# A change to a kernel

A Trainium2 kernel in raw Bass. Each change is traced through the code before it is run; then its result is given, and at the end why.

## The inputs

From the reference program:

~~~python
kernel_name = 'mk_cond_resid_d2_seqx_r8_0d1b16'
~~~

The reference program's inputs, by name, type and shape:

~~~text
x: float32 [8, 128, 512]
itok_Bx16_0_63: int32 [8, 16]
itok_B_207_1644: int32 [8]
itok_B_0_7: int32 [8]
L0_cond_Wq: float32 [4096, 512]
L0_cond_Wk: float32 [1024, 512]
L0_cond_Wv: float32 [1024, 512]
L0_cond_Wo: float32 [512, 4096]
L0_cond_q_norm_w: float32 [128]
L0_cond_k_norm_w: float32 [128]
L0_cond_k_cache: float32 [64, 32, 8, 128]
L0_cond_v_cache: float32 [64, 32, 8, 128]
L1_cond_W: float32 [512, 512]
L1_cond_Wr: float32 [8, 512]
L1_cond_A: float32 [8, 16, 512]
L1_cond_B: float32 [8, 512, 16]
~~~

## The kernel

This version passes the check below. Parts that the changes do not touch are left out, as marked.

~~~python
from contextlib import ExitStack
import numpy as np
import concourse.bass as bass
from concourse import mybir
F32 = mybir.dt.float32
F32R = mybir.dt.float32r
BF16 = mybir.dt.bfloat16
I32 = mybir.dt.int32
U32 = mybir.dt.uint32
ALU = mybir.AluOpType
ACT = mybir.ActivationFunctionType
AX_X = mybir.AxisListType.X
P = 128
B = 8
S = 128
HID = 512
D = 128
HALF = D // 2
HK = 8
REP = 4
PAGES, PSIZE, NPP = 64, 32, 16
L = PSIZE * NPP
KEYS = L + S
KT = KEYS // P
CT = L // P
KH = KEYS // 2
KC = HID // P
QW = REP * D
WW = QW + 2 * D
NH = REP + 1
G = HK * B
E, R = 8, 16
ER = E * R
WL = HID + ER + E
WLH = WL // 2
HB = B // 2
SCALE = 1.0 / float(np.sqrt(D))
NORM_EPS = 1e-6
MASKED = -1e30
LANG_BIAS = 5.0
LORA_SCALING = 32.0 / 16.0
THETA = 10000.0
C_INVF = 0
C_IDENT = C_INVF + HALF
C_EXPERT = C_IDENT + P
C_ROW = C_EXPERT + E
C_SLOT = C_ROW + 1
C_END = C_SLOT + 1
I_BLOCK = 0
I_LEN = I_BLOCK + B * CT
I_LANG = I_LEN + B
I_END = I_LANG + B
TWO_PI = 2.0 * np.pi
TWO_PI_A = round(TWO_PI * 2**12) / 2**12
TWO_PI_B = float(np.float32(TWO_PI - TWO_PI_A))
PI_BELOW = 3.1415925
BANKS = (("Q", "T0", "QT", "T3"), ("O", "Y", "TN"), ("T1", "KTC"), ("T2", "KV"))
NBANK = len(BANKS)
SPLITS = KC + 2
WP = KC * WW // B
WP1 = KC * WL // B
OP = REP * HID // B
MASK_AT = {1: [2, 3], 2: [4, 5], 3: [6, 7]}
W_AT = {2: [2], 3: [4], 4: [6]}
W_MID = {1: 0, 2: 1, 3: 3, 4: 5, 5: 7}
for n in range(B, HK * B):
    W_AT[n - 3] = [n]
WO_AT = {4: [0], 5: [1], 6: [3], 7: [5], 8: [7]}
WO_MID = {6: 2, 7: 4, 8: 6}
for n in range(B, (HK - 1) * B + 2):
    WO_AT[n + 1] = [n]
RING = 3
WARM = 20
TURN_X = {(B - 1, "QT"): 3, (B - 1, "KTC"): 4, (B - 1, "KTN"): 5}
SECOND = {(G - 2, "Q"): (0, 0), (G - 2, "KV"): (0, 1), (G - 1, "Q"): (1, 0), (G - 1, "KV"): (1, 1)}
def attention_lora(nc, xT, x, wqkv, wo, kv, normw, kpos, consts, ints, w1, wB, out):
    with ExitStack() as ctx:
        def sb(name, shape, dt=F32):
            return ctx.enter_context(nc.sbuf_tensor(name, shape, dt))
        def sem(name):
            return ctx.enter_context(nc.semaphore(name))
# ... lines 82 to 85 left out
        wo_hi, wo_lo = sb("wo_hi", [P, 2, REP * HID], F32R), sb("wo_lo", [P, 2, REP * HID], F32R)
        xsplit = nc.dram_tensor("xsplit", (B, P, 2, KC * S), F32).ap()
# ... lines 88 to 104 left out
        pt_hi, pt_lo = sb("pt_hi", [P, KT, REP, S], F32R), sb("pt_lo", [P, KT, REP, S], F32R)
# ... lines 106 to 132 left out
        def head_weights(h):
            return (w_hi[:, h % 2, :].rearrange("p (k n) -> p k n", k=KC),
                    w_lo[:, h % 2, :].rearrange("p (k n) -> p k n", k=KC))
        def split_cols(g):
            if 2 <= g < HB:
                return w_hi[:, 1, (g + 2) * KC * S:(g + 3) * KC * S], w_lo[:, 1, (g + 2) * KC * S:(g + 3) * KC * S]
            return xt_hi[:, g % 2, :], xt_lo[:, g % 2, :]
        def xt_tile(part, g, k):
            return split_cols(g)[part][:, k * S:(k + 1) * S]
        def final_x(b):
            if b < 2:
                return wo_hi[:, 0, (b + 1) * HID:(b + 2) * HID], wo_lo[:, 0, (b + 1) * HID:(b + 2) * HID]
            if b < 6:
                return w_hi[:, 1, b * KC * S:(b + 1) * KC * S], w_lo[:, 1, b * KC * S:(b + 1) * KC * S]
            return xt_hi[:, b % 2, :], xt_lo[:, b % 2, :]
        def w_piece(n):
            return slice(n % B * (WP if n < (HK - 1) * B else WP1), (n % B + 1) * (WP if n < (HK - 1) * B else WP1))
        def wo_piece(n):
            return slice(n % B * OP, (n % B + 1) * OP)
        def first_w(k):
            return (wr, u, rot, m2)[k][:].rearrange("p h d -> p (h d)")[:, 0:QW]
        first_kv = w_raw[:].rearrange("p r n -> p (r n)")[:, 0:KC * 2 * D].rearrange("p (k n) -> p k n", k=KC)
        first_wo = y[:, HB:B, :].rearrange("p b h -> p (b h)")
        ps_s = ctx.enter_context(nc.psum_tensor("ps_s", [P, 2, 2, 512], F32))
        ps_w = ctx.enter_context(nc.psum_tensor("ps_w", [P, NBANK, 512], F32))
        s_ints, s_cst, s_nw, s_kpos = sem("ints_landed"), sem("consts_landed"), sem("norms_landed"), sem("key_numbers_landed")
        s_xt = [sem(f"x_transposed{n}_of_a_half_landed") for n in range(HB)]
        s_y, s_out = [sem(f"x{n}_of_a_half_landed") for n in range(HB)], sem("out_stored")
# ... lines 161 to 169 left out
        pe_xt, pe_ar, pe_half, pe_ht, pe_out = sem("pe_xt"), sem("pe_ar"), sem("pe_half"), sem("pe_ht"), sem("pe_out")
# ... lines 171 to 176 left out
        d_qt, d_ktc, d_ktn, d_max, d_pt = sem("d_qt"), sem("d_ktc"), sem("d_ktn"), sem("d_max"), sem("d_pt")
        d_recip, d_olo, d_y = sem("d_recip"), sem("d_olo"), sem("d_y")
        d_base, d_gate, d_lg, d_gd, d_hg, d_ht, d_fin = sem("d_base"), sem("d_gate"), sem("d_lg"), sem("d_gd"), sem("d_hg"), sem("d_ht"), sem("d_fin")
# ... lines 180 to 183 left out
        def has(g):
            return 0 <= g < G
        def wait(eng, s, g, per=1, nth=None):
            count = g * per + (per if nth is None else nth)
            if g >= 0:
                eng.wait_ge(s, count)
        def wait_kv(eng, g):
            eng.wait_ge(s_kv[g % 2], 64 * (g // 2 + 1))
        def bank(unit):
            return ps_w[:, [unit in users for users in BANKS].index(True), :]
        def new_keys_bank():
            return ps_s[:, 1, 1, 512 - S:512]
        def queries_turned_bank(g):
            return bank("QT")
        def x_turned_bank(unit):
            return ps_s[:, 1, 1, :] if unit == "KTN" else bank(unit)
        def query_bank(g):
            return bank("O") if g in (1, 2) else bank("Q")
        def keys_values_bank(g):
            return bank("O") if g == 0 else bank("KV")
        def probs_bank(s, h):
            return bank("O") if (s, h) == (0, 2) else bank(f"T{h}")
        def new_probs_bank(s):
            return bank("KV") if s == 0 else bank("TN")
        FREES = {"O": (d_olo, 1, 1, -1), "T0": (d_pt, 5, 1, 0), "Q": (a_q, 1, 1, 2), "T1": (d_pt, 5, 2, 0),
                 "QT": (d_qt, 1, 1, 1), "KTC": (d_ktc, 1, 1, 1), "Y": (d_y, 1, 1, -1),
                 "T2": (d_pt, 5, 3, 0), "KV": (a_kv, 1, 1, 2), "T3": (d_pt, 5, 4, 0), "TN": (d_pt, 5, 5, 0)}
        def turned(s, unit):
            return TURN_X.get((s - (G - B), unit))
        def wait_bank(pe, s, unit):
            users = [users for users in BANKS if unit in users][0]
            n = users.index(unit)
            while True:
# ... lines 217 to 231 left out
                if has(s + off):
                    wait(pe, freed, s + off, per, nth)
                    return
        def three_passes(out_ap, pairs, start=True, stop=True, before=None):
            n = len(pairs)
            last = None
            for k, (a_hi, a_lo, b_hi, b_lo) in enumerate(pairs):
                if before is not None:
                    before(k)
                nc.tensor.matmul(out_ap, a_hi, b_hi, start=start and k == 0, stop=False)
                nc.tensor.matmul(out_ap, a_hi, b_lo, start=False, stop=False)
                last = nc.tensor.matmul(out_ap, a_lo, b_hi, start=False, stop=stop and k == n - 1)
            return last
        def final_turn_bank(c):
            return ps_s[:, 1, 0, :] if c < HB - 1 else ps_w[:, 2 + c % 2, :]
        def halves_bank(b, half):
            return bank("KV" if half else "Q") if b < 2 else ps_s[:, b % 2, half, :]
        def base_half(b, half):
            return (halves_bank(b, 1)[:, 0:HID - WLH], slice(WLH, HID)) if half else (halves_bank(b, 0)[:, 0:WLH], slice(0, WLH))
        def expert_bank(b):
            return halves_bank(b, 1)[:, HID - WLH:WLH]
        def result_bank(b):
            return (ps_w[:, 2, :], ps_w[:, 3, :], ps_w[:, 0, :], ps_s[:, 0, 1, :],
                    ps_w[:, 2, :], ps_w[:, 3, :], ps_s[:, 0, 0, :], ps_s[:, 1, 0, :])[b]
        kpos_stage = wo_raw[:].rearrange("p r n -> p (r n)")[:, 0:KEYS]
        def xt_stage(c):
            return by_chunk(y[:, c, :])
        def by_chunk(cols):
            return cols.rearrange("p (k s) -> p k s", k=KC)
        hflat = w_raw[:].rearrange("p r n -> p (r n)")[:, 0:B * ER]
        block = ctx.enter_context(nc.Block())
        @block.sync
        def _(sp):
            def x_transposed(c):
                if c >= HB:
                    sp.wait_ge(d_wolo, c - HB + 1)
                cols = slice(c % HB * S, (c % HB + 1) * S)
                sp.dma_start(xt_stage(c), xT[c // HB].rearrange("p (k n) -> p k n", k=KC)[:, :, cols]
                             ).then_inc(s_xt[c % HB], 16)
            def keep_x(c):
                sp.wait_ge(a_xhi, c + 1)
                sp.wait_ge(d_xlo, c + 1)
                for part in range(2):
                    sp.dma_start(xsplit[c, :, part, :], split_cols(c)[part].bitcast(F32)).then_inc(s_xkept[c % 2], 16)
            def fetch_x(g):
                sp.wait_ge(pe_kv, g - 1)
                if g < B + 2:
                    sp.wait_ge(s_xkept[g % 2], 32 * (B // 2))
                sp.dma_start(xt_hi[:, g % 2, :].bitcast(F32), xsplit[g % B, :, 0, :]).then_inc(s_xback[g % 2], 16)
                sp.wait_ge(pe_s, 4 * (g - 3) + 2)
                sp.dma_start(xt_lo[:, g % 2, :].bitcast(F32), xsplit[g % B, :, 1, :]).then_inc(s_xback[g % 2], 16)
            def natural_x(half):
                sp.wait_ge(d_xlo, (half + 1) * HB)
                for j in range(HB):
                    sp.dma_start(y[:, half * HB + j, :], x[half * HB + j]).then_inc(s_y[j], 16)
            def w_load(n):
                sp.wait_ge(d_wlo, SPLITS + max(0, n - RING + 1))
                src = wqkv[n // B + 1] if n < (HK - 1) * B else w1
                c = w_piece(n)
                sp.dma_start(w_raw[:, n % RING, 0:c.stop - c.start], src[:, c]).then_inc(s_wraw[n % RING], 16)
            def wo_load(n):
                if n == 0:
                    sp.wait_ge(d_mask, B)
                if n >= RING:
                    sp.wait_ge(d_wolo, REP + n - RING + 1)
                src = wo[n // B + 1] if n < (HK - 1) * B else wB
                sp.dma_start(wo_raw[:, n % RING, :], src[:, wo_piece(n)]).then_inc(s_woraw[n % RING], 16)
            def first_queries(k):
                sp.dma_start(first_w(k), w0[:, k, 0:QW]).then_inc(s_w0[k], 16)
            w0 = wqkv[0].rearrange("p (k n) -> p k n", k=KC)
            x_transposed(0)
            for c in range(2):
                k = slice(c * KC // 2, (c + 1) * KC // 2)
                sp.dma_start(first_kv[:, k, :], w0[:, k, QW:WW]).then_inc(s_w0kv[c], 16)
            for k in range(KC):
                first_queries(k)
            x_transposed(1)
            sp.dma_start(nw[:].rearrange("p h d -> p (h d)"), normw[:, :]).then_inc(s_nw, 16)
            wait_kv(sp, 0)
            x_transposed(2)
            sp.dma_start(kpos_stage, kpos[:, :]).then_inc(s_kpos, 16)
            x_transposed(3)
            sp.dma_start(first_wo, wo[0]).then_inc(s_wo0, 16)
            keep_x(0)
            keep_x(1)
            for s in range(G):
                if s == 0:
                    keep_x(2)
                    keep_x(3)
                    natural_x(0)
                if s > B:
                    wait(sp, pe_s, s, 4, 3)
                if s + 1 in W_MID:
                    w_load(W_MID[s + 1])
                for n in W_AT.get(s + 1, ()):
                    w_load(n)
                if s == 0:
                    x_transposed(HB)
                elif s == 1:
                    for c in range(HB + 1, B):
                        x_transposed(c)
                if HB <= s + 3 < B:
                    keep_x(s + 3)
                if s == HB:
                    natural_x(1)
                if s > B:
                    wait(sp, pe_t, s, 4, 2)
                if s + 1 in WO_MID:
                    wo_load(WO_MID[s + 1])
                for n in WO_AT.get(s + 1, ()):
                    wo_load(n)
                if B <= s + 4 < G:
                    fetch_x(s + 4)
            for b in range(B):
                sp.wait_ge(d_fin, b + 1)
                sp.dma_start(out[b], y[:, b, :]).then_inc(s_out, 16)
            sp.wait_ge(s_out, 16 * B)
        @block.gpsimd
        def _(pool):
            nc.gpsimd.memset(mhalf[:], -0.5).then_inc(p_init, 1)
            nc.gpsimd.memset(top[:], 0.0).then_inc(p_init, 1)
            def gather(g):
                pool.wait_ge(d_rows, 1)
                nc.gpsimd.tensor_scalar(rows[:, g % B, :], rows[:, g % B, :], float(PAGES * PSIZE), None,
                                        ALU.add).then_inc(p_rows, 1)
            def gather_dma(g):
                wait(pool, p_rows, g)
                wait(pool, pe_ktc, g - 2)
                wait(pool, p_v, g - 2, 2)
                for t in range(CT):
                    pool.indirect_dma_start(kv_raw[:, g % 2, t, :], None, kv[:, :],
                                            bass.IndirectOffsetOnAxis(rows[:, g % B, t:t + 1], 0)
                                            ).then_inc(s_kv[g % 2], 16)
            def inverse_norms(g):
                wait(pool, d_ss, g)
                if g == 1:
                    pool.wait_ge(a_scaled, 2)
                    pool.wait_ge(d_scaled, NH - 2)
                nc.gpsimd.tensor_scalar(meansq[:], sumsq[:], 1.0 / D, NORM_EPS, ALU.mult, ALU.add).then_inc(p_ms, 1)
                wait(pool, p_ms, g - 1)
                nc.gpsimd.tensor_tensor(rstd[:], meansq[:], mhalf[:], ALU.pow).then_inc(p_rstd, 1)
            def times_cosine(g):
                wait(pool, d_u, g)
                wait(pool, pe_ktn, g - 1)
                nc.gpsimd.tensor_tensor(rot[:].rearrange("p h (t d) -> p (h t) d", t=2),
                                        u[:].rearrange("p h (t d) -> p (h t) d", t=2),
                                        cos[:, g % B, :].unsqueeze(1).to_broadcast([P, 2 * NH, HALF]),
                                        ALU.mult).then_inc(p_m1, 1)
            def step(s):
                g1 = s + 1
                if has(g1):
# ... lines 383 to 390 left out
                    for a, c in ((0, HALF), (HALF, 0)):
                        nc.gpsimd.tensor_tensor(rot[:, :, a:a + HALF], rot[:, :, a:a + HALF],
                                                m2[:, :, c:c + HALF], ALU.add).then_inc(p_rot, 1)
                if has(s):
                    cached, new = kv_raw[:, s % 2, :, D:2 * D], raw[:, s % 2, QW + D:WW]
# ... lines 396 to 414 left out
        def _(act):
            def split_x(c):
                act.wait_ge(s_xt[c % HB], 16 * (c // HB + 1))
                if c >= HB:
                    wait(act, pe_kv, c - 2)
                    act.wait_ge(s_xkept[c % 2], 32 * (c // 2))
                nc.scalar.activation(by_chunk(split_cols(c)[0]), xt_stage(c), ACT.Copy).then_inc(a_xhi, 1)
# ... lines 422 to 434 left out
            def wo_split(n):
                h = n // B + 1
                if n % B == 0:
                    wait(act, pe_y, B * (h - 1) - 1)
                act.wait_ge(s_woraw[n % RING], 16 * (n // RING + 1))
                nc.scalar.activation(wo_hi[:, h % 2, wo_piece(n)], wo_raw[:, n % RING, :], ACT.Copy).then_inc(a_wohi, 1)
            def first_wo_split(h):
                if h == 0:
                    act.wait_ge(s_wo0, 16)
                c = slice(h * HID, (h + 1) * HID)
                nc.scalar.activation(wo_hi[:, 0, c], first_wo[:, c], ACT.Copy).then_inc(a_wohi, 1)
            def expert_products(b):
                act.wait_ge(pe_ar, b + 1)
                act.wait_ge(d_lg, b + 1)
                if b == 0:
                    act.wait_ge(d_wlo, SPLITS + HK * B)
                if b < 2:
                    act.wait_ge(d_base, 2 * b + 2)
                elif b < B - 2:
                    act.wait_ge(d_base, 2 * b + 1)
                nc.scalar.activation(hflat[:, b * ER:(b + 1) * ER], expert_bank(b)[:, 0:ER], ACT.Copy).then_inc(a_h, 1)
            def sines():
                act.wait_ge(d_ang, 1)
                ang = ps[:, 0, 0:B * HALF].rearrange("p (b d) -> p b d", b=B)
                nc.scalar.activation(sin[:, :, 0:HALF], ang, ACT.Sin).then_inc(a_sincos, 1)
            def minus_sines():
                act.wait_ge(a_sincos, 1)
                nc.scalar.activation(sin[:, :, HALF:D], sin[:, :, 0:HALF], ACT.Copy, scale=-1.0).then_inc(a_sincos, 1)
            def cosines():
                act.wait_ge(d_ang, 2)
                absang = ps[:, 1, 0:B * HALF].rearrange("p (b d) -> p b d", b=B)
                nc.scalar.activation(cos[:], absang, ACT.Sin, bias=halfpi[:, 0:1], scale=-1.0).then_inc(a_sincos, 1)
            def turn_x(s, unit):
                c = turned(s, unit)
                if c is not None:
                    act.wait_ge(pe_xt, c + 1)
                    nc.scalar.activation(final_x(c)[0], x_turned_bank(unit), ACT.Copy).then_inc(a_xhi, 1)
            def final_turn(c):
                act.wait_ge(pe_xt, c + 1)
                if c == 0:
                    act.wait_ge(pe_y, G - B)
                elif c == 2:
                    act.wait_ge(pe_kv, G)
                nc.scalar.activation(final_x(c)[0], final_turn_bank(c), ACT.Copy).then_inc(a_xhi, 1)
            def queries(g):
                wait(act, pe_q, g)
                wait(act, d_u, g - 2)
                nc.scalar.activation(raw[:, g % 2, 0:QW], query_bank(g), ACT.Copy).then_inc(a_q, 1)
            def keys_values(g):
                wait(act, pe_kv, g)
                wait(act, p_v, g - 2, 2)
                nc.scalar.activation(raw[:, g % 2, QW:WW], keys_values_bank(g)[:, 0:2 * D], ACT.Copy).then_inc(a_kv, 1)
            def squares(g):
                wait(act, a_kv, g)
                wait(act, a_q, g)
                wait(act, d_m2, g - 1)
                wait(act, p_m1, g - 2)
                if g == 0:
                    act.wait_ge(d_wlo, SPLITS)
                elif g == 1:
                    act.wait_ge(d_cos, 1)
                nc.scalar.activation((wr if g == 0 else u)[:].rearrange("p h d -> p (h d)"), raw[:, g % 2, 0:QW + D],
                                     ACT.Square).then_inc(a_sq, 1)
            def turned_queries(g):
                wait(act, pe_qt, g)
                nc.scalar.activation(qt_hi[:], queries_turned_bank(g), ACT.Copy).then_inc(a_qt, 1)
            def cached_keys(g):
                wait(act, pe_ktc, g)
                nc.scalar.activation(kt_hi[:, 0:L], bank("KTC"), ACT.Copy).then_inc(a_ktc, 1)
            def new_keys(g):
                wait(act, pe_ktn, g)
                nc.scalar.activation(kt_hi[:, L:KEYS], new_keys_bank(), ACT.Copy).then_inc(a_ktn, 1)
            def exps(s, h):
                wait(act, d_max, s, 4, h + 1)
                nc.scalar.activation(ps[:, h, :], ps[:, h, :], ACT.Exp, bias=negmax[:, s % 2, h:h + 1], scale=-1.0,
                                     accum_out=rowsum[:, s % 2, h:h + 1]).then_inc(a_exp, 1)
            def norm(s, h):
                wait(act, d_recip, s, 4, h + 1)
                nc.scalar.activation(ps[:, h, :], ps[:, h, :], ACT.Copy, scale=recip[:, s % 2, h:h + 1]).then_inc(a_norm, 1)
            def probs(s, h):
                wait(act, pe_t, s, 4, h + 1)
                nc.scalar.activation(pt_hi[:, 0:CT, h, :], probs_bank(s, h).rearrange("p (t q) -> p t q", t=CT),
                                     ACT.Copy).then_inc(a_pt, 1)
            def new_probs(s):
                wait(act, pe_tn, s)
                nc.scalar.activation(pt_hi[:, CT, :, :].rearrange("p h q -> p (h q)"), new_probs_bank(s), ACT.Copy).then_inc(a_pt, 1)
            def values(s):
                wait_kv(act, s)
                wait(act, a_kv, s)
                wait(act, pe_o, s - 1)
                nc.scalar.activation(v_hi[:, 0:CT, :], kv_raw[:, s % 2, :, D:2 * D], ACT.Copy).then_inc(a_vhi, 1)
                nc.scalar.activation(v_hi[:, CT, :], raw[:, s % 2, QW + D:WW], ACT.Copy).then_inc(a_vhi, 1)
# ... lines 527 to 610 left out
            def first_kv_high(c):
                act.wait_ge(s_w0kv[c], 16)
                k = slice(c * KC // 2, (c + 1) * KC // 2)
                nc.scalar.activation(wh[:, k, QW:WW], first_kv[:, k, :], ACT.Copy).then_inc(a_whi, 1)
# ... lines 615 to 643 left out
            def second_expert(c):
                act.wait_ge(d_gd, c + 1)
                nc.scalar.activation(ge[:, c * HB:(c + 1) * HB], gd[:, c * HB:(c + 1) * HB], ACT.Exp).then_inc(a_ge, 1)
            def gated(c):
                act.wait_ge(pe_ht, c + 1)
                nc.scalar.activation(pt_hi[:, c, :, :].rearrange("p h q -> p (h q)"), ps_w[:, c, :], ACT.Copy).then_inc(a_ht, 1)
            expert_products(3)
            second_expert(0)
# ... lines 652 to 661 left out
        def _(dve):
            def low(out_ap, full, hi):
                return nc.vector.tensor_tensor(out_ap, full, hi.bitcast(F32), ALU.subtract)
            def w_split(n):
                dve.wait_ge(a_whi, SPLITS + n + 1)
                h, c = n // B + 1, w_piece(n)
                low(w_lo[:, h % 2, c], w_raw[:, n % RING, 0:c.stop - c.start], w_hi[:, h % 2, c]).then_inc(d_wlo, 1)
            def wo_split(n):
                dve.wait_ge(a_wohi, REP + n + 1)
                h, c = n // B + 1, wo_piece(n)
                low(wo_lo[:, h % 2, c], wo_raw[:, n % RING, :], wo_hi[:, h % 2, c]).then_inc(d_wolo, 1)
            def first_wo_split(h):
                dve.wait_ge(a_wohi, h + 1)
                c = slice(h * HID, (h + 1) * HID)
                low(wo_lo[:, 0, c], first_wo[:, c], wo_hi[:, 0, c]).then_inc(d_wolo, 1)
            def split_x(c):
                dve.wait_ge(a_xhi, c + 1)
                low(by_chunk(split_cols(c)[1]), xt_stage(c), by_chunk(split_cols(c)[0])).then_inc(d_xlo, 1)
            def masks(b0, b1):
                for b in range(b0, b1):
                    nc.vector.tensor_scalar(mask[:, b, :], kpos_stage, lenf[:, b:b + 1], MASKED, ALU.is_ge,
                                            ALU.mult).then_inc(d_mask, 1)
            def biases():
                for b in range(B):
                    nc.vector.tensor_scalar(lang_bias[:, b, :], cst[:, C_EXPERT:C_ROW], langf[:, b:b + 1], LANG_BIAS,
                                            ALU.is_equal, ALU.mult).then_inc(d_bias, 1)
            def biased(b):
                dve.wait_ge(pe_ar, b + 1)
                nc.vector.tensor_tensor(logits[:, b, :], expert_bank(b)[:, ER:ER + E], lang_bias[:, b, :],
                                        ALU.add).then_inc(d_lg, 1)
            def add_half(b, half):
                if half == 0 and b < 2:
                    dve.wait_ge(pe_half, b + 1)
                product, cols = base_half(b, half)
                nc.vector.tensor_tensor(y[:, b, cols], product, y[:, b, cols], ALU.add).then_inc(d_base, 1)
            def add_base(b):
                for half in (1, 0):
                    add_half(b, half)
            def final_turn(c):
                dve.wait_ge(a_xhi, B + c + 1)
                low(final_x(c)[1], final_turn_bank(c), final_x(c)[0]).then_inc(d_xlo, 1)
            def turn_x(s, unit):
                c = turned(s, unit)
                if c is not None:
                    dve.wait_ge(a_xhi, B + c + 1)
                    low(final_x(c)[1], x_turned_bank(unit), final_x(c)[0]).then_inc(d_xlo, 1)
            def sums_of_squares(g):
                wait(dve, a_sq, g)
                wait(dve, p_rstd, g - 1)
                nc.vector.tensor_reduce(sumsq[:], (wr if g == 0 else u)[:], AX_X, ALU.add).then_inc(d_ss, 1)
            def times_sine(g):
                wait(dve, d_u, g)
                if g == 0:
                    dve.wait_ge(a_sincos, 2)
                elif g == 1:
                    dve.wait_ge(d_rot, 2)
                wait(dve, p_rot, g - 2, 2)
                nc.vector.tensor_tensor(m2[:], u[:], sin[:, g % B, :].unsqueeze(1).to_broadcast([P, NH, D]),
                                        ALU.mult).then_inc(d_m2, 1)
            def turned_queries(g):
                wait(dve, a_qt, g)
                low(qt_lo[:], queries_turned_bank(g), qt_hi[:]).then_inc(d_qt, 1)
            def cached_keys(g):
                wait(dve, a_ktc, g)
                low(kt_lo[:, 0:L], bank("KTC"), kt_hi[:, 0:L]).then_inc(d_ktc, 1)
            def new_keys(g):
                wait(dve, a_ktn, g)
                low(kt_lo[:, L:KEYS], new_keys_bank(), kt_hi[:, L:KEYS]).then_inc(d_ktn, 1)
            def halves(keys):
                return keys.rearrange("p (c k) -> p c k", c=2)
            def rowmax(s, h):
                if s < B and h == 0:
                    dve.wait_ge(d_mask, s + 1)
                wait(dve, pe_s, s, 4, h + 1)
                wait(dve, pe_tn, s - 1)
                nc.vector.tensor_tensor_reduce(out=halves(ps[:, h, :]), in0=ps_s[:, h % 2, :, 0:KH], in1=halves(mask[:, s % B, :]),
                                               scale=-SCALE, scalar=3.0e38, op0=ALU.add, op1=ALU.min,
                                               accum_out=negmax[:, s % 2, h:h + 1]).then_inc(d_max, 1)
            def over_sum(s, h):
                wait(dve, a_exp, s, 4, h + 1)
                wait(dve, a_norm, s - 2, 4)
                nc.vector.reciprocal(recip[:, s % 2, h:h + 1], rowsum[:, s % 2, h:h + 1]).then_inc(d_recip, 1)
            def probs(s, h):
                wait(dve, a_pt, s, 5, h + 1)
                low(pt_lo[:, 0:CT, h, :], probs_bank(s, h).rearrange("p (t q) -> p t q", t=CT),
                    pt_hi[:, 0:CT, h, :]).then_inc(d_pt, 1)
            def new_probs(s):
                wait(dve, a_pt, s, 5)
                low(pt_lo[:, CT, :, :].rearrange("p h q -> p (h q)"), new_probs_bank(s),
                    pt_hi[:, CT, :, :].rearrange("p h q -> p (h q)")).then_inc(d_pt, 1)
            def normed(g):
                wait(dve, p_wr, g - 1)
                wait(dve, d_ss, g)
                nc.vector.tensor_tensor(u[:].rearrange("p h d -> p (h d)"), raw[:, g % 2, 0:QW + D],
                                        wr[:].rearrange("p h d -> p (h d)"), ALU.mult).then_inc(d_u, 1)
# ... lines 757 to 778 left out
            def step(s):
# ... lines 780 to 840 left out
                if has(s - 1):
                    wait(dve, pe_y, s - 1)
                    yb = y[:, (s - 1) % B, :]
                    nc.vector.tensor_tensor(yb, bank("Y"), yb, ALU.add).then_inc(d_y, 1)
                if has(g1):
                    turned_queries(g1)
# ... lines 847 to 867 left out
            def tab(ins):
                ins.then_inc(d_gate, 1)
                n_tab[0] += 1
                dve.wait_ge(d_gate, n_tab[0])
# ... lines 872 to 876 left out
            def first_w_low(k):
                dve.wait_ge(a_whi, 2 + k + 1)
                low(wl[:, k, 0:QW], first_w(k), wh[:, k, 0:QW]).then_inc(d_wlo, 1)
            def first_kv_low(c):
                dve.wait_ge(a_whi, c + 1)
                k = slice(c * KC // 2, (c + 1) * KC // 2)
                low(wl[:, k, QW:WW], first_kv[:, k, :], wh[:, k, QW:WW]).then_inc(d_wlo, 1)
            def largest(b):
                dve.wait_ge(d_lg, b + 1)
                nc.vector.max(out=top[:, b, 0:8], in_=logits[:, b, :]).then_inc(d_gate, 1)
                n_tab[0] += 1
            def gates(c):
                half = slice(c * HB, (c + 1) * HB)
                batches = range(c * HB, (c + 1) * HB)
                def first_index(n, values):
                    for b in batches:
                        nc.vector.max_index(out=topi[:, n, b, :], in_max=top[:, b, n:n + 8], in_values=values[:, b, :]).then_inc(d_gate, 1)
                    n_tab[0] += HB
                    dve.wait_ge(d_gate, n_tab[0])
                    tab(nc.vector.tensor_copy(topf[:, n, half].unsqueeze(2), topi[:, n, half, 0:1]))
                    tab(nc.vector.tensor_tensor(gate[:, n, half, :], cst[:, C_EXPERT:C_ROW].unsqueeze(1).to_broadcast([P, HB, E]),
                                                topf[:, n, half].unsqueeze(2).to_broadcast([P, HB, E]), ALU.is_equal))
# ... lines 899 to 901 left out
                tab(nc.vector.scalar_tensor_tensor(out=others[:, half, :], in0=gate[:, 0, half, :], scalar=MASKED, in1=logits[:, half, :],
                                                   op0=ALU.mult, op1=ALU.add))
                first_index(1, others)
                dve.wait_ge(a_ge, c + 1)
                tab(nc.vector.tensor_scalar(gs[:, half], ge[:, half], 1.0, None, ALU.add))
                tab(nc.vector.reciprocal(gd[:, half], gs[:, half]))
                tab(nc.vector.tensor_scalar(gw[:, 0, half], gd[:, half], LORA_SCALING, None, ALU.mult))
                tab(nc.vector.tensor_tensor(gw[:, 1, half], gw[:, 0, half], ge[:, half], ALU.mult))
                for n in range(2):
                    tab(nc.vector.tensor_tensor(gate[:, n, half, :], gate[:, n, half, :],
                                                gw[:, n, half].unsqueeze(2).to_broadcast([P, HB, E]), ALU.mult))
                tab(nc.vector.tensor_tensor(gate[:, 0, half, :], gate[:, 0, half, :], gate[:, 1, half, :], ALU.add))
                dve.wait_ge(a_h, (c + 1) * HB)
                hh = hflat[:, c * HB * ER:(c + 1) * HB * ER].rearrange("p (e r) -> p e r", r=R)
                nc.vector.tensor_tensor(hh, hh, gate[:, 0, half, :].rearrange("p b e -> p (b e)").unsqueeze(2).to_broadcast([P, HB * E, R]),
                                        ALU.mult).then_inc(d_hg, 1)
            def less_turns(part):
                tab(nc.vector.scalar_tensor_tensor(out=ang, in0=turns, scalar=-part, in1=ang, op0=ALU.mult, op1=ALU.add))
            tab(nc.vector.memset(halfpi[:], float(np.pi / 2)))
            dve.wait_ge(s_ints, 16)
# ... lines 922 to 924 left out
            dve.wait_ge(s_cst, 16)
            tab(nc.vector.tensor_scalar(blkf[:], blkf[:], float(PSIZE), cst[:, C_SLOT:C_SLOT + 1], ALU.mult, ALU.add))
            nc.vector.tensor_scalar(rows[:], blkf[:], -float(PAGES * PSIZE), None, ALU.add).then_inc(d_rows, 1)
            tab(nc.vector.tensor_scalar(pos[:], lenf[:], cst[:, C_ROW:C_ROW + 1], None, ALU.add))
            tab(nc.vector.tensor_tensor(ang, cst[:, C_INVF:C_INVF + HALF].unsqueeze(1).to_broadcast([P, B, HALF]),
                                        pos[:].unsqueeze(2).to_broadcast([P, B, HALF]), ALU.mult))
# ... lines 931 to 951 left out
            wait(dve, d_ss, 0)
            nc.vector.tensor_scalar(meansq[:], sumsq[:], 1.0 / D, NORM_EPS, ALU.mult, ALU.add).then_inc(d_ms, 1)
            times_sine(0)
            dve.wait_ge(a_sincos, 3)
# ... lines 956 to 959 left out
            for a, c in ((0, HALF), (HALF, 0)):
                nc.vector.tensor_tensor(rot[:, :, a:a + HALF], rot[:, :, a:a + HALF], m2[:, :, c:c + HALF], ALU.add).then_inc(d_rot, 1)
            dve.wait_ge(d_rot, 2)
            wait(dve, p_rstd, 0)
            for h in range(NH - 1, 1, -1):
                nc.vector.tensor_scalar(rot[:, h, :], rot[:, h, :], rstd[:, h:h + 1], None, ALU.mult).then_inc(d_scaled, 1)
            cached_keys(0)
            turned_queries(0)
            new_keys(0)
            sums_of_squares(1)
            split_x(2)
            dve.wait_ge(s_kpos, 16)
            masks(0, 1)
            first_step()
            for s in range(1, G + 1):
                step(s)
            def gated(c):
                dve.wait_ge(a_ht, c + 1)
                low(pt_lo[:, c, :, :].rearrange("p h q -> p (h q)"), ps_w[:, c, :],
                    pt_hi[:, c, :, :].rearrange("p h q -> p (h q)")).then_inc(d_ht, 1)
            def add_experts(b):
                dve.wait_ge(pe_out, b + 1)
                nc.vector.tensor_tensor(y[:, b, :], result_bank(b), y[:, b, :], ALU.add).then_inc(d_fin, 1)
            biased(5)
            add_base(5)
            largest(5)
            gated(0)
            final_turn(B - 1)
            for b in range(B - 2, B):
                biased(b)
                largest(b)
            gates(1)
            add_experts(0)
            add_experts(1)
            gated(1)
            for b in range(2, B):
                add_experts(b)
        @block.tensor
        def _(pe):
            def turn_x(s, unit):
                c = turned(s, unit)
                if c is None:
                    return
                wait(pe, d_y, G - B + c)
                if unit == "KTN":
                    wait(pe, d_max, s, 4)
                else:
                    wait_bank(pe, s, unit)
                for k in range(KC):
                    last = nc.tensor.transpose(x_turned_bank(unit)[:, k * S:(k + 1) * S], y[:, c, k * P:(k + 1) * P], ident)
                last.then_inc(pe_xt, 1)
            w1h = w_hi[:, 0, 0:KC * WL].rearrange("p (k n) -> p k n", k=KC)
            w1l = w_lo[:, 0, 0:KC * WL].rearrange("p (k n) -> p k n", k=KC)
            def x_tiles(b, c0, c1):
                x_hi, x_lo = final_x(b)
                return [(x_hi[:, k * S:(k + 1) * S], x_lo[:, k * S:(k + 1) * S], w1h[:, k, c0:c1], w1l[:, k, c0:c1])
                        for k in range(KC)]
            def final_turn(c, ready):
                wait(pe, d_y, G - B + c)
                pe.wait_ge(*ready)
                for k in range(KC):
                    last = nc.tensor.transpose(final_turn_bank(c)[:, k * S:(k + 1) * S], y[:, c, k * P:(k + 1) * P], ident)
                last.then_inc(pe_xt, 1)
            def half_layer(s, unit):
                if (s, unit) not in SECOND:
                    return
                b, half = SECOND[s, unit]
                pe.wait_ge(d_wlo, SPLITS + HK * B)
                pe.wait_ge(d_xlo, B + b + 1)
                wait_bank(pe, s, unit)
                three_passes(halves_bank(b, half)[:, 0:WLH], x_tiles(b, half * WLH, (half + 1) * WLH)
                             ).then_inc(pe_ar if half else pe_half, 1)
            def free_second_layer(b):
                pe.wait_ge(d_xlo, B + (6 if b == HB - 1 else b + 1))
                if b < HB:
                    pe.wait_ge(d_max, 4 * G - 1 + b % 2)
                else:
                    pe.wait_ge(a_h, b - 1)
                    pe.wait_ge(d_base, 2 * (b - 1))
            def second_layer(b):
                free_second_layer(b)
                for k, (a_hi, a_lo, b_hi, b_lo) in enumerate(x_tiles(b, 0, WL)):
                    for n, (a, w) in enumerate(((a_hi, b_hi), (a_hi, b_lo), (a_lo, b_hi))):
                        for half in range(2):
                            last = nc.tensor.matmul(halves_bank(b, half)[:, 0:WLH], a, w[:, half * WLH:(half + 1) * WLH],
                                                    start=k == 0 and n == 0, stop=k == KC - 1 and n == 2)
                last.then_inc(pe_ar, 1)
            def experts_alone(b):
                free_second_layer(b)
                three_passes(expert_bank(b), x_tiles(b, HID, WL)).then_inc(pe_ar, 1)
            def project_queries(g):
                if g < B:
                    pe.wait_ge(d_xlo, g + 1)
                else:
                    pe.wait_ge(s_xback[g % 2], 32 * ((g - B) // 2 + 1))
                    if g % B == 0:
                        pe.wait_ge(d_wlo, SPLITS + g)
                if g == 1:
                    wait(pe, a_kv, 0)
                elif g == 2:
                    wait(pe, a_q, 1)
                elif g > 2:
                    wait_bank(pe, g - 2, "Q")
                def weights_split(k):
                    if g == 0:
                        pe.wait_ge(d_wlo, 2 + k + 1)
                    elif g == 2 and k == KC // 2:
                        turn_probs(0, 1)
                wh, wl = head_weights(g // B)
                three_passes(query_bank(g), [(xt_tile(0, g, k), xt_tile(1, g, k), wh[:, k, 0:QW], wl[:, k, 0:QW])
                                         for k in range(KC)], before=weights_split).then_inc(pe_q, 1)
            def turn_new_keys(g):
                nc.tensor.transpose(new_keys_bank(), rot[:, REP, :], ident).then_inc(pe_ktn, 1)
            def project_keys_values(g):
                if g == 2:
                    wait(pe, a_kv, 1)
                elif g > 2:
                    wait_bank(pe, g - 2, "KV")
                def between(k):
                    if g == 0:
                        pe.wait_ge(d_wlo, k // 2 + 1)
                wh, wl = head_weights(g // B)
                three_passes(keys_values_bank(g)[:, 0:2 * D], [(xt_tile(0, g, k), xt_tile(1, g, k), wh[:, k, QW:WW], wl[:, k, QW:WW])
                                                      for k in range(KC)], before=between).then_inc(pe_kv, 1)
            def turn_queries(g):
                if g == 0:
                    pe.wait_ge(a_scaled, 2)
                    pe.wait_ge(d_scaled, NH - 2)
                    wait(pe, a_q, 0)
                else:
                    wait(pe, p_rot, g - 1, 2)
                    wait_bank(pe, g - 1, "QT")
                for h in range(REP):
                    last = nc.tensor.transpose(queries_turned_bank(g)[:, h * S:(h + 1) * S], rot[:, h, :], ident)
                last.then_inc(pe_qt, 1)
            def turn_cached_keys(g):
                wait_kv(pe, g)
                wait_bank(pe, g - 1, "KTC")
                for t in range(CT):
                    last = nc.tensor.transpose(bank("KTC")[:, t * P:(t + 1) * P], kv_raw[:, g % 2, t, 0:D], ident)
                last.then_inc(pe_ktc, 1)
# ... lines 1101 to 1113 left out
            def turn_probs(s, h):
                wait(pe, a_norm, s, 4, h + 1)
                if s > 0 or h == 3:
                    wait_bank(pe, s, f"T{h}")
                elif h == 2:
                    wait(pe, a_q, 2)
                for t in range(CT):
                    last = nc.tensor.transpose(probs_bank(s, h)[:, t * S:(t + 1) * S], ps[:, h, t * P:(t + 1) * P], ident)
                last.then_inc(pe_t, 1)
            def turn_new_probs(s):
                if s == 0:
                    wait(pe, a_kv, 2)
                else:
                    wait_bank(pe, s, "TN")
                for h in range(REP):
                    last = nc.tensor.transpose(new_probs_bank(s)[:, h * S:(h + 1) * S], ps[:, h, L:KEYS], ident)
                last.then_inc(pe_tn, 1)
            def first_step():
                for h in range(REP):
                    scores(0, h)
                project_keys_values(2)
                turn_probs(0, 0)
                project_queries(2)
                turn_queries(1)
                turn_cached_keys(1)
                turn_new_keys(1)
                turn_probs(0, 2)
                turn_probs(0, 3)
                turn_new_probs(0)
            def step(s):
# ... lines 1144 to 1152 left out
                if has(s):
                    scores(s, 2)
                if has(s) and s >= G - HB + 1:
                    final_turn(s - (G - HB + 1), (d_max, 4 * s + 2))
                if has(s - 1):
                    wait(pe, d_pt, s - 1, 5)
                    wait(pe, p_v, s - 1, 2)
                    wait_bank(pe, s, "O")
                    three_passes(bank("O"), [(v_hi[:, t, :], v_lo[:, t, :],
                                              pt_hi[:, t, :, :].rearrange("p h q -> p (h q)"),
                                              pt_lo[:, t, :, :].rearrange("p h q -> p (h q)")) for t in range(KT)]
                                 ).then_inc(pe_o, 1)
                if s == G:
                    second_layer(3)
                    final_turn(B - 2, (d_pt, 5 * G))
                    second_layer(4)
                if has(s) and s >= G - HB + 1:
                    pe.wait_ge(d_xlo, B + s - (G - HB + 1) + 1)
                if has(s):
# ... lines 1172 to 1175 left out
                if has(s - 1):
# ... lines 1177 to 1179 left out
                    def output_weights_split(h):
                        if s == 1:
                            pe.wait_ge(d_wolo, h + 1)
                        elif (s - 1) % B == 0 and h == 0:
                            pe.wait_ge(d_wolo, REP + s - 1)
                    three_passes(bank("Y"), [(o_hi[:, h * S:(h + 1) * S], o_lo[:, h * S:(h + 1) * S],
                                              wo_hi[:, side, h * HID:(h + 1) * HID], wo_lo[:, side, h * HID:(h + 1) * HID])
                                             for h in range(REP)], before=output_weights_split).then_inc(pe_y, 1)
                if has(g1):
# ... lines 1189 to 1199 left out
            pe.wait_ge(s_cst, 16)
            for _ in range(WARM):
                nc.tensor.transpose(ps_s[:, 0, 0, 0:P], ident, ident)
            pe.wait_ge(d_xlo, 1)
            project_keys_values(0)
            project_queries(0)
            project_queries(1)
            project_keys_values(1)
            turn_cached_keys(0)
            turn_queries(0)
            turn_new_keys(0)
            first_step()
            for s in range(1, G + 1):
                step(s)
            def turn_gated(c):
                pe.wait_ge(d_hg, c + 1)
                for j in range(HB):
                    b = c * HB + j
                    last = nc.tensor.transpose(ps_w[:, c, j * S:(j + 1) * S], hflat[:, b * ER:(b + 1) * ER], ident)
                last.then_inc(pe_ht, 1)
            def lora(b):
                c, j = b // HB, b % HB
                if j == 0:
                    pe.wait_ge(d_ht, c + 1)
                if b == 0:
                    pe.wait_ge(d_wolo, REP + (HK - 1) * B + 2)
                if b == 3:
                    pe.wait_ge(a_h, B - 1)
                if b in (4, 5):
                    pe.wait_ge(d_fin, b - 3)
                three_passes(result_bank(b), [(pt_hi[:, c, j, :], pt_lo[:, c, j, :], wo_hi[:, 0, 0:HID], wo_lo[:, 0, 0:HID])],
                             start=b < B - 2).then_inc(pe_out, 1)
            second_layer(5)
            pe.wait_ge(d_y, G)
            turn_gated(0)
            final_turn(B - 1, (d_pt, 5 * G))
            experts_alone(6)
            experts_alone(7)
            for b in range(HB):
                lora(b)
            three_passes(result_bank(6), x_tiles(6, 0, HID), stop=False)
            last_base = x_tiles(B - 1, 0, HID)
            three_passes(result_bank(B - 1), last_base[0:KC // 2], stop=False)
            turn_gated(1)
            three_passes(result_bank(B - 1), last_base[KC // 2:KC], start=False, stop=False)
            for b in range(HB, B):
                lora(b)
def kernel(**inputs):
    import concourse.bacc as _bacc
    from concourse.bass_utils import run_bass_kernel_spmd as _run
    a = {k: np.asarray(v) for k, v in inputs.items()}
    rows = np.arange(P)
    def tiles(m):
        return m.reshape(KC, P, -1).transpose(1, 0, 2).reshape(P, -1)
    x = a["x"]
    xT = x.transpose(2, 0, 1).reshape(KC, P, 2, B * S // 2).transpose(2, 1, 0, 3).reshape(2, P, -1)
    q, k, v = (a["L0_cond_" + n].T for n in ("Wq", "Wk", "Wv"))
    wqkv = np.stack([tiles(np.concatenate([q[:, h * QW:(h + 1) * QW], k[:, h * D:(h + 1) * D], v[:, h * D:(h + 1) * D]], 1))
                     for h in range(HK)])
    wo = a["L0_cond_Wo"].T.reshape(HK, REP, D, HID).transpose(0, 2, 1, 3).reshape(HK, P, -1)
    kv = np.concatenate([a["L0_cond_k_cache"], a["L0_cond_v_cache"]], -1).transpose(2, 0, 1, 3).reshape(HK * PAGES * PSIZE, 2 * D)
    normw = np.broadcast_to(np.concatenate([a["L0_cond_q_norm_w"]] * REP + [a["L0_cond_k_norm_w"]]), (P, NH * D))
    w1 = tiles(np.concatenate([a["L1_cond_W"].T, a["L1_cond_A"].reshape(ER, HID).T, a["L1_cond_Wr"].T], 1))
    wB = a["L1_cond_B"].transpose(0, 2, 1).reshape(ER, HID)
    consts = np.zeros((P, C_END), np.float32)
    consts[:, C_INVF:C_IDENT] = np.float32(1) / (THETA ** (np.arange(0, D, 2) / D)).astype(np.float32)
    consts[:, C_IDENT:C_EXPERT] = np.eye(P)
    consts[:, C_EXPERT:C_ROW] = np.arange(E)
    consts[:, C_ROW] = rows
    consts[:, C_SLOT] = rows % PSIZE
    kpos = np.empty((P, KEYS), np.float32)
    kpos[:, 0:L] = np.arange(L)
    kpos[:, L:KEYS] = -2.0**32
    ints = np.empty((P, I_END), np.int32)
    pages = a["itok_Bx16_0_63"].reshape(B, CT, P // PSIZE)[:, :, rows // PSIZE]
    ints[:, I_BLOCK:I_LEN] = pages.transpose(2, 0, 1).reshape(P, B * CT)
    ints[:, I_LEN:I_LANG] = a["itok_B_207_1644"]
    ints[:, I_LANG:I_END] = a["itok_B_0_7"]
    arrays = {"xT": xT, "x": x, "wqkv": wqkv, "wo": wo, "kv": kv, "normw": normw, "kpos": kpos, "consts": consts, "ints": ints,
              "w1": w1, "wB": wB}
    arrays = {n: np.ascontiguousarray(m) for n, m in arrays.items()}
    nc = _bacc.Bacc("TRN2", target_bir_lowering=False, num_devices=1)
    args = {n: nc.dram_tensor(n, m.shape, mybir.dt.from_np(m.dtype), kind="ExternalInput").ap() for n, m in arrays.items()}
    out = nc.dram_tensor("out", (B, S, HID), F32, kind="ExternalOutput").ap()
    attention_lora(nc, *args.values(), out)
    r = _run(nc, [arrays], core_ids=[0])
    return r.results[0]["out"]
~~~

## The check

Each version is built for the chip and then run in the instruction-level simulator with its race detector on. The run must end, and the outputs must be finite and agree with the reference within bounds. A version can fail by a data race, a semaphore race, a deadlock, NaN or inf, wrong values, a read of memory that it has not written, or a refusal by the build. The simulator fills memory that was never written with NaN and refuses most reads of bytes that still belong to an earlier tile. The race detector takes semaphore waits and drains, with what follows from them, as order. Queue order serves between TensorE's matmuls and transposes, except in the row-tile case below; on another engine it does not order a compute instruction's write after an earlier compute instruction's read, whatever the distance. It also counts as data races, when nothing orders them, two engines on one PSUM bank and 32-partition quadrant, reads included; two matmuls from different row tiles of one tiling mode into one bank and quadrant; and two Pool instructions in which different Q7 cores both read or both write the same 16 partitions, the cores being counted from each operand's start partition. A wait on an engine's compute instruction covers its earlier compute instructions. Most reads of SBUF or PSUM bytes last written under another tensor's name are refused, padding included.

## Change 1, to the kernel above

~~~diff
--- before.py
+++ after.py
@@ -342,10 +342,14 @@
                     wo_load(n)
                 if B <= s + 4 < G:
                     fetch_x(s + 4)
-            for b in range(B):
+            for b in range(B - 1):
                 sp.wait_ge(d_fin, b + 1)
                 sp.dma_start(out[b], y[:, b, :]).then_inc(s_out, 16)
-            sp.wait_ge(s_out, 16 * B)
+            for half in range(2):
+                cols = slice(half * HID // 2, (half + 1) * HID // 2)
+                sp.wait_ge(d_fin, B + half)
+                sp.dma_start(out[B - 1, :, cols], y[:, B - 1, cols]).then_inc(s_out, 16)
+            sp.wait_ge(s_out, 16 * (B + 1))
         @block.gpsimd
         def _(pool):
             nc.gpsimd.memset(mhalf[:], -0.5).then_inc(p_init, 1)
@@ -992,8 +996,12 @@
             add_experts(0)
             add_experts(1)
             gated(1)
-            for b in range(2, B):
+            for b in range(2, B - 1):
                 add_experts(b)
+            for half in range(2):
+                cols = slice(half * HID // 2, (half + 1) * HID // 2)
+                dve.wait_ge(pe_out, B + half)
+                nc.vector.tensor_tensor(y[:, B - 1, cols], result_bank(B - 1)[:, cols], y[:, B - 1, cols], ALU.add).then_inc(d_fin, 1)
         @block.tensor
         def _(pe):
             def turn_x(s, unit):
@@ -1039,6 +1047,8 @@
             def second_layer(b):
                 free_second_layer(b)
                 for k, (a_hi, a_lo, b_hi, b_lo) in enumerate(x_tiles(b, 0, WL)):
+                    if b == HB + 1 and k == KC // 2:
+                        final_turn(B - 1, (d_pt, 5 * G))
                     for n, (a, w) in enumerate(((a_hi, b_hi), (a_hi, b_lo), (a_lo, b_hi))):
                         for half in range(2):
                             last = nc.tensor.matmul(halves_bank(b, half)[:, 0:WLH], a, w[:, half * WLH:(half + 1) * WLH],
@@ -1230,20 +1240,20 @@
                 three_passes(result_bank(b), [(pt_hi[:, c, j, :], pt_lo[:, c, j, :], wo_hi[:, 0, 0:HID], wo_lo[:, 0, 0:HID])],
                              start=b < B - 2).then_inc(pe_out, 1)
             second_layer(5)
-            pe.wait_ge(d_y, G)
             turn_gated(0)
-            final_turn(B - 1, (d_pt, 5 * G))
             experts_alone(6)
             experts_alone(7)
             for b in range(HB):
                 lora(b)
             three_passes(result_bank(6), x_tiles(6, 0, HID), stop=False)
-            last_base = x_tiles(B - 1, 0, HID)
-            three_passes(result_bank(B - 1), last_base[0:KC // 2], stop=False)
             turn_gated(1)
-            three_passes(result_bank(B - 1), last_base[KC // 2:KC], start=False, stop=False)
-            for b in range(HB, B):
+            three_passes(result_bank(B - 1), x_tiles(B - 1, 0, HID), stop=False)
+            for b in range(HB, B - 1):
                 lora(b)
+            for half in range(2):
+                cols = slice(half * HID // 2, (half + 1) * HID // 2)
+                three_passes(result_bank(B - 1)[:, cols], [(pt_hi[:, 1, HB - 1, :], pt_lo[:, 1, HB - 1, :],
+                                                            wo_hi[:, 0, cols], wo_lo[:, 0, cols])], start=False, stop=half == 1).then_inc(pe_out, 1)
 def kernel(**inputs):
     import concourse.bacc as _bacc
     from concourse.bass_utils import run_bass_kernel_spmd as _run
~~~

### Trace

1. The diff by hunk.
- Sync: seven whole stores of `out[b]`, then two column halves of `out[B - 1]`, gated by `d_fin` 8 and 9. The last wait becomes `s_out` 144.
- Vector: `add_experts` for 2..6, then two halves for batch 7 that wait on `pe_out` 8 and 9, read `result_bank(7)[:, cols]` and write `y[:, 7, cols]`.
- `second_layer`: at `b == 5`, `k == 2`, calls `final_turn(7, ...)`, which writes `final_turn_bank(7)` and increments `pe_xt`.
- Tensor tail: drops `pe.wait_ge(d_y, G)` and the later `final_turn`; moves `turn_gated(1)` ahead of the whole base product of batch 7; splits the LoRA product of batch 7 into halves, each incrementing `pe_out`.

2. Store counts. Stores b = 0..6 give 7 * 16 = 112 on `s_out`, and two halves add 32, so 144 = 16 * 9 matches `16 * (B + 1)`. Only that full total is waited on, so which store supplies an increment does not matter. `d_fin` is raised by `add_experts` 0..6 (values 1..7) and by the halves (8, 9). Half 0 of the store waits for 8 and half 1 for 9. All `d_fin` increments come from the vector engine, and Vector is a strict FIFO in the Trainium skill's PSUM page. Closed.

3. Shapes. `out[B - 1, :, cols]` is 128 x 256, and `y[:, 7, cols]` is 128 x 256. Half 0 covers columns 0..255, half 1 covers 256..511. The two `y` halves are disjoint, so storing half 0 while Vector writes half 1 touches different bytes. Closed.

4. `pe_out` counts. `lora(0)`..`lora(3)` give 1..4, and `lora(4)`..`lora(6)` give 5..7. The two halves give 8 and 9. Vector waits 3..7 for batches 2..6, then `B + half` = 8, 9. The counts agree.

5. Moved `final_turn(7)`: which bank? `c < HB - 1` is false, so it is `ps_w[:, 2 + 7 % 2, :]` = `ps_w[:, 3, :]`. The open accumulation of `second_layer(5)` is in `halves_bank(5, half)` = `ps_s[:, 1, half, :]`. The transposes therefore clear no bits of that group.
Could bank 3 still have readers? Bank 3 holds T2, KV and `halves_bank(1, 1)`. `free_second_layer(5)` runs before the loop and waits `a_h` >= 4 and `d_base` >= 8; this covers `expert_products(1)` and both `add_half(1, 0)` and `add_half(1, 1)`. `expert_products` itself waits `d_lg`, so `biased(1)` is covered too. T2 is covered by `(d_pt, 5 * G)`.

6. Moved `final_turn(7)`: can it hang? It waits `d_y` at G - B + 7 + 1 = G and `d_pt` 5G. The `d_y` G increment comes in Vector's `step(G)`, after `pe_y` G, and the tensor engine issues that Y product in `step(G)`, before `second_layer(5)`. The first printed need of `pe_ar` 6 is `biased(5)`, after Vector's last `step`. Some Vector `step` lines are left out and are not guessed at. No printed line closes a cycle. `pe_xt` still reaches 8 only after `final_turn(6)` made it 7.

7. Removed `d_y` wait before `turn_gated(0)`: is its order lost? `second_layer(5)` now contains a wait for `d_y` G, on the same queue and earlier. `turn_gated(0)` writes `ps_w[:, 0]`, freed by `d_pt` 5G and `d_base` 8, both already waited. `ps_w[:, 1]`, for `turn_gated(1)`, held Y, whose reader is covered by `d_y` G. Closed.

8. Bank 3 after the turn. The next writer is `lora(1)`, with `result_bank(1)` = `ps_w[:, 3, :]`. Before it, `experts_alone(7)` waits `d_xlo` >= B + 8, which is Vector's `final_turn(7)`, which itself follows the scalar read through `a_xhi`. The bank is free.

9. `turn_gated(1)` moved earlier. It waits `d_hg` 2, made by `gates(1)`, which needs `a_h` 8 and the biased logits of 6 and 7. Their products `experts_alone(6)` and `experts_alone(7)` precede it on the queue, and Vector runs `gates(1)` before `add_experts(0)`. Lines of the scalar tail are left out; nothing printed makes `d_hg` 2 depend on the base product of batch 7.

10. Base product of batch 7 into `result_bank(7)` = `ps_s[:, 1, 0, :]`. The previous contents are `halves_bank(5, 0)`, read by `add_half(5, 0)`. `experts_alone(7)` waited `d_base` >= 12, which is all of batch 5. The first matmul starts the group over all 512 columns, and the rest accumulate. `lora(4)`, `lora(5)` and `lora(6)` go to `ps_w` 2, `ps_w` 3 and `ps_s[:, 0, 0]`, so that group stays intact. The halves have `start=False` and add to set bits in their own columns. The arithmetic is right: 256 columns each, with K = 128 rows of `pt_hi[:, 1, 3, :]`.

11. Split tail: is the read of half 0 ordered with the writes of half 1? The tensor engine issues three matmuls on `result_bank(B - 1)[:, 0:256]`, the last one raising `pe_out` to 8. It then issues three more on `result_bank(B - 1)[:, 256:512]`, with no wait in between: the loop holds only `three_passes(...)`, called without `before`.
Vector performs `dve.wait_ge(pe_out, B + half)` with 8, then reads `result_bank(B - 1)[:, cols]` for columns 0..255. That read comes after half 0 but has no edge to half 1, since `pe_out` 9 is only waited for afterwards. Nothing makes the tensor engine wait for `d_fin` 8.

12. Do disjoint columns save it? Both accesses are in `ps_s[:, 1, 0, :]`, one 512-column fp32 bank of 2 KiB, across all four quadrants. The Trainium skill's PSUM page says that a tensor write and a vector read on one bank and quadrant collide even at disjoint columns, that the hardware does not arbitrate, and that guarding must be by bank and quadrant. The check counts exactly this pair as a data race when unordered. The passing form raised `pe_out` once, after the whole bank was finished. Here the missing edge does not depend on hidden lines: after half 1 no tensor instruction remains, and before it no wait is printed.

13. Remaining places. Vector's two halves read PSUM as one input and `y` in SBUF as the other, so only one input is in PSUM. `stop=False` on half 0 can leave the group open at the read; the PSUM page says that the hardware allows a synchronised read of a partial sum, which does not settle what the simulator does. Half 1's read waits `pe_out` 9, after all writes.

14. Weighing. Counts, shapes, moved turns and freed banks all close on printed waits. The one open pair is Vector's half-0 read against the tensor engine's half-1 matmuls in bank `ps_s[:, 1, 0]`, unordered on every schedule. The forecast is a PSUM bank conflict reported as a data race.

Verdict before the run: it fails with a data race (chance of passing: 4 in 100).

### Result

The version failed with a data race.

~~~text
PsumBankConflict: PSUM bank conflict (core 0): DVE READ(ps_s) and the earlier PE WRITE(ps_s) both use PSUM bank 2, partitions 0-31, and nothing orders them: the earlier instruction is PE instruction #6935 and engine DVE is only synchronized with PE instructions through #6932.
Prior Instruction I-19229 :  PE Matmult out=[dt.float32@ps_s_set+1280:[[2048, 128], [1, 256]]] in=[dt.float32r@wo_hi_set+256:[[4096, 128], [1, 256]], dt.float32r@pt_lo_set+896:[[2560, 128], [1, 128]]] start_tensor_calc=False stop_tensor_calc=True tile_size=(128, 128) tile_position=(0, 0)  update:S[pe_out]++1
Current Instruction I-10421 : DVE TensorTensor wait:S[pe_out]>=8 out=[dt.float32@y_set+3584:[[4096, 128], [1, 256]]] in=[dt.float32@ps_s_set+1024:[[2048, 128], [1, 256]], dt.float32@y_set+3584:[[4096, 128], [1, 256]]] op=AluOpType.add  update:S[d_fin]++1
~~~

## Trying a fix

Steps 11 and 12 found this fault. In `ps_s` bank 2, DVE reads from offset 1024 once `pe_out` is 8, covering PE through #6932; half 1's last matmul, #6935, writes from offset 1280. The halves need separate banks to keep the overlap.

~~~diff
--- before.py
+++ after.py
@@ -1002,5 +1002,5 @@
                 cols = slice(half * HID // 2, (half + 1) * HID // 2)
                 dve.wait_ge(pe_out, B + half)
-                nc.vector.tensor_tensor(y[:, B - 1, cols], result_bank(B - 1)[:, cols], y[:, B - 1, cols], ALU.add).then_inc(d_fin, 1)
+                nc.vector.tensor_tensor(y[:, B - 1, cols], halves_bank(B - 1, half)[:, cols], y[:, B - 1, cols], ALU.add).then_inc(d_fin, 1)
         @block.tensor
         def _(pe):
@@ -1248,11 +1248,13 @@
             three_passes(result_bank(6), x_tiles(6, 0, HID), stop=False)
             turn_gated(1)
-            three_passes(result_bank(B - 1), x_tiles(B - 1, 0, HID), stop=False)
+            for half in range(2):
+                c0, c1 = half * HID // 2, (half + 1) * HID // 2
+                three_passes(halves_bank(B - 1, half)[:, c0:c1], x_tiles(B - 1, c0, c1), stop=False)
             for b in range(HB, B - 1):
                 lora(b)
             for half in range(2):
                 cols = slice(half * HID // 2, (half + 1) * HID // 2)
-                three_passes(result_bank(B - 1)[:, cols], [(pt_hi[:, 1, HB - 1, :], pt_lo[:, 1, HB - 1, :],
-                                                            wo_hi[:, 0, cols], wo_lo[:, 0, cols])], start=False, stop=half == 1).then_inc(pe_out, 1)
+                three_passes(halves_bank(B - 1, half)[:, cols], [(pt_hi[:, 1, HB - 1, :], pt_lo[:, 1, HB - 1, :],
+                                                            wo_hi[:, 0, cols], wo_lo[:, 0, cols])], start=False).then_inc(pe_out, 1)
 def kernel(**inputs):
     import concourse.bacc as _bacc
~~~

Half 0 stays in `ps_s[:, 1, 0, :]` and half 1 moves to `ps_s[:, 1, 1, :]`, so the early read and the later matmuls use different banks. The new bank last held `expert_bank(7)`; its readers precede `d_hg` 2, which `turn_gated(1)` awaits before the base product. Each half starts and ends its own group, and the counts stay. The remaining risk is a fault in the moved turns, hidden by left-out lines. Chance of passing: 91 in 100.

The patched version passed the check.

The run confirms, in the simulator, that the early read and half 1's writes need no order between them once they are in separate banks; the patched version was not run on a chip. The patch cures the fault and keeps both column halves, their stores and the moved turns. It gives up the single base product of batch 7: 12 matmuls of 512 columns become 24 of 256, and the result of batch 7 now takes a second bank, `ps_s[:, 1, 1, :]`.

## Why change 1 failed

The deciding rule, in the Trainium skill's PSUM page and in the check, is order by bank and quadrant; disjoint columns do not help. Before the change, `lora(7)` raised `pe_out` once, after the last matmul into the bank, and `add_experts(7)` read only then. A chip is exposed too wherever the two accesses overlap in time: that page measures an error and wrong reads for such overlapping pairs.

The trace in hindsight. Steps 11 and 12 decided it, and they hold. Step 9 left the scalar tail open and step 6 some of Vector's `step`; the patched version keeps the moved `final_turn(B - 1, ...)` and the earlier `turn_gated(1)`, and its pass settles both for the simulator. The earlier `turn_gated(1)` also serves the repair: its wait for `d_hg` 2 frees the second bank before the base product.

To carry over. When a PSUM result is drained in column halves to overlap with the product of the other half, check whether both halves lie in one bank and quadrant. If they do, either the reader's wait has to cover the last matmul into that bank, or the later matmuls have to wait for the read.
